# A change to a kernel

A Trainium2 kernel in raw Bass for eight cores. Each change is traced through the code before it is run; then its result is given, and at the end why.

## The inputs

From the reference program:

~~~python
kernel_name = 'mk_seq_postln_d1_jaxref_1024_3ed59e'
def setup_inputs(seed: int = 0):
    np.random.seed(seed)
    _w = jnp.asarray
    def _L0_attn_setup():
        import jax, jax.numpy as jnp
        import numpy as np
        import math
        D_MODEL = 1024
        N_HEADS = 16
        HEAD_DIM = D_MODEL // N_HEADS
        ROT_DIM = min(32, D_MODEL // 4)
        def _xavier(key, fan_in, fan_out):
            lim = math.sqrt(6.0 / (fan_in + fan_out))
            return jax.random.uniform(key, (fan_in, fan_out), jnp.float32, -lim, lim)
        key = jax.random.key(seed)
        ks = jax.random.split(key, 6)
        x = jax.random.normal(ks[0], (2, 2048, D_MODEL), jnp.float32)
        Wq = _xavier(ks[1], D_MODEL, D_MODEL)
        Wk = _xavier(ks[2], D_MODEL, D_MODEL)
        Wv = _xavier(ks[3], D_MODEL, D_MODEL)
        Wr = _xavier(ks[4], D_MODEL, N_HEADS * ROT_DIM)
        Wo = _xavier(ks[5], D_MODEL, D_MODEL)
        z = jnp.zeros((D_MODEL,), jnp.float32)
        zr = jnp.zeros((N_HEADS * ROT_DIM,), jnp.float32)
        return {'x': x, 'Wq': Wq, 'bq': z, 'Wk': Wk, 'bk': z, 'Wv': Wv, 'bv': z, 'Wr': Wr, 'br': zr, 'Wo': Wo, 'bo': z}
    _L0_attn_in = _L0_attn_setup()
    def _L0_ffn_setup():
        import jax, jax.numpy as jnp
        import numpy as np
        B, S, D, O, E, K = (4, 2048, 1024, 1024, 8, 2)
        key = jax.random.key(seed)
        ks = jax.random.split(key, 5)
        scale_in = 1.0 / np.sqrt(D)
        x = jax.random.normal(ks[0], (B, S, D), dtype=jnp.float32)
        gate_w = jax.random.uniform(ks[1], (E, D), jnp.float32, -scale_in, scale_in)
        gate_b = jax.random.uniform(ks[2], (E,), jnp.float32, -scale_in, scale_in)
        expert_w = jax.random.uniform(ks[3], (E, D, O), jnp.float32, -scale_in, scale_in)
        expert_b = jax.random.uniform(ks[4], (E, O), jnp.float32, -scale_in, scale_in)
        return {'x': x, 'gate_w': gate_w, 'gate_b': gate_b, 'expert_w': expert_w, 'expert_b': expert_b}
    _L0_ffn_in = _L0_ffn_setup()
    _d = {
        "L0_attn_x": _L0_attn_in["x"],
        "L0_attn_Wq": _L0_attn_in["Wq"],
        "L0_attn_bq": _L0_attn_in["bq"],
        "L0_attn_Wk": _L0_attn_in["Wk"],
        "L0_attn_bk": _L0_attn_in["bk"],
        "L0_attn_Wv": _L0_attn_in["Wv"],
        "L0_attn_bv": _L0_attn_in["bv"],
        "L0_attn_Wr": _L0_attn_in["Wr"],
        "L0_attn_br": _L0_attn_in["br"],
        "L0_attn_Wo": _L0_attn_in["Wo"],
        "L0_attn_bo": _L0_attn_in["bo"],
        "L0_ffn_gate_w": _L0_ffn_in["gate_w"],
        "L0_ffn_gate_b": _L0_ffn_in["gate_b"],
        "L0_ffn_expert_w": _L0_ffn_in["expert_w"],
        "L0_ffn_expert_b": _L0_ffn_in["expert_b"],
    }
    _x0 = _d["L0_attn_x"]
    _d["L0_attn_x"] = jax.random.normal(jax.random.fold_in(jax.random.key(seed), 1), (4, 4096, 1024), dtype=_x0.dtype)
    del _x0
    return _d
~~~

## The kernel

This version passes the check below. Parts that the changes do not touch are left out, as marked.

~~~python
import math
import numpy as np
from contextlib import ExitStack
import concourse.bass as bass
import concourse.mybir as mybir
from concourse.bass_utils import run_bass_kernel_spmd
F32 = mybir.dt.float32
BF16 = mybir.dt.bfloat16
U32 = mybir.dt.uint32
AF = mybir.ActivationFunctionType
ALU = mybir.AluOpType
AX = mybir.AxisListType
B, S, D = 4, 4096, 1024
H, DH, DR = 16, 64, 32
DC = DH + DR
SCALE = 1.0 / math.sqrt(DC)
E = 8
SQ = S // 2
NKV = S // 512
NQ = SQ // 512
NKC = S // 128
NTC = SQ // 128
VW = 2 * DH + 1
VL = NKC * VW
KQV = 2 * S + 2 * SQ + VL
NCST = 330
NT = 39
def declare(nc):
    t = {}
    for (name, shape) in (("xt", [NKV, 128, 8 * 512]), ("x_q", [SQ, D]),
                          ("wqkvr", [28, 128, D]), ("wo", [D, D]), ("gw_fm", [128, 64]), ("gb", [E]),
                          ("ew", [E, D, D]), ("eb", [E, D]),
                          ("b_fm", [128, 28]), ("bo", [D]),
                          ("ident", [128, 128]), ("cst", [128, NCST])):
        t[name] = nc.dram_tensor(name, shape, F32, kind="ExternalInput")
    t["out"] = nc.dram_tensor("out", [SQ, D], F32, kind="ExternalOutput")
    t["ks"] = nc.dram_tensor("ks", [D, 2 * S], BF16)
    t["rs"] = nc.dram_tensor("rs", [H * DR, 2 * S], BF16)
    t["qs"] = nc.dram_tensor("qs", [D, 2 * SQ], BF16)
    t["nk"] = nc.dram_tensor("nk", [H, 2 * S], BF16)
    t["nq"] = nc.dram_tensor("nq", [H, 2 * SQ], BF16)
    t["vscr"] = nc.dram_tensor("vscr", [128, H, VL], BF16)
    t["wsp"] = [nc.dram_tensor(f"wsp{i}", [(E + 1) * 128, 8 * D], BF16) for i in range(2)]
    t["h1s"] = nc.dram_tensor("h1s", [SQ, 2 * D], BF16)
    t["ysc"] = nc.dram_tensor("ysc", [NT * 128, D], F32)
    return t
class Mem:
    def __init__(self, nc, st):
        self.nc, self.st = nc, st
    def sb(self, name, shape, dt=F32):
        return self.st.enter_context(self.nc.sbuf_tensor(name, shape, dt))
    def ps(self, name, shape):
        return self.st.enter_context(self.nc.psum_tensor(name, shape, F32))
    def sem(self, name):
        return self.st.enter_context(self.nc.semaphore(name))
def consts(nc, g):
    m = Mem(nc, g)
    return {"id": m.sb("id_sb", [128, 128]), "idb": m.sb("idb", [128, 128], BF16),
            "onesb": m.sb("onesb", [128, 128], BF16), "b_fm": m.sb("b_fm_sb", [128, 28]),
            "c1024": m.sb("c1024", [128, 1]), "ceps": m.sb("ceps", [128, 1]),
            "czero": m.sb("czero", [128, 1]), "cn30": m.sb("cn30", [128, 1])}
def phase1(nc, t, c, ao, kqv0, s_vst, s_head0):
    NPJ = 4
    NW = 8 * (E + 1)
    NU = 28
    LEAD = 4
    with ExitStack() as st:
# ... lines 68 to 99 left out
        s_w = [m.sem("s_w0"), m.sem("s_w1")]
# ... lines 101 to 119 left out
        NEV = first_ev(NKV)
# ... lines 121 to 129 left out
        with nc.Block() as blk:
# ... lines 131 to 193 left out
                def unit(u):
                    e.wait_ge(s_w[u % 2], 16 * (u // 2 + 1))
                    e.copy(unit_ap(w_h, u), wst[u % 2][:, :].rearrange("p (i c) -> p i c", i=8, c=128)
                           ).then_inc(s_wh, 1)
# ... lines 198 to 250 left out
            def _(e):
                def unit(u):
                    e.wait_ge(s_wh, u + 1)
                    e.tensor_sub(unit_ap(w_l, u), wst[u % 2][:, :].rearrange("p (i c) -> p i c", i=8, c=128),
                                 unit_ap(w_h, u)).then_inc(s_wl, 1)
                def piece(gt, i):
                    e.wait_ge(s_xh, 4 * gt + i + 1)
                    e.tensor_sub(xfm_l[gt % 2][:, i * D:(i + 1) * D], xst[:, i * D:(i + 1) * D],
                                 xfm_h[gt % 2][:, i * D:(i + 1) * D]).then_inc(s_xl, 1)
                e.memset(c["c1024"][:, :], 1.0 / 1024.0).then_inc(s_c, 1)
                e.memset(c["ceps"][:, :], 1e-5)
                e.memset(c["czero"][:, :], 0.0)
                e.memset(c["cn30"][:, :], -1e30)
                unit(0)
                for i in range(4):
                    piece(0, i)
# ... lines 267 to 424 left out
def phase2(nc, t, c, ao, kqv0, s_wo, s_vst, s_head0):
    QB = 1024
    NB = SQ // QB
    NIT = H * NB * NKC
    LAG = 4
    NP = 6
# ... lines 431 to 449 left out
            def _(e):
                def head(hh):
                    pb = hh % 2
                    if hh >= 2:
                        e.wait_ge(s2av, NB * NKC * (hh - 1))
                    if hh > 0:
                        load_k(e, t, kqv[pb], hh, s2d[pb])
                        load_q(e, t, kqv[pb], hh, s2d[pb])
                    e.dma_start(v2[pb], bass.AP(t["vscr"], hh * VL, [[H * VL, 128], [1, VL]])
                                ).then_inc(s2d[pb], 16)
                e.wait_ge(s_vst, 16 * NKV)
                for hh in range(H):
                    head(hh)
                e.wait_ge(s2av, NB * NKC * (H - 1))
                for ot in range(2):
                    e.dma_start(kqv0[:, ot * 8 * D:(ot + 1) * 8 * D],
                                t["wsp"][ot][E * 128:(E + 1) * 128, :]).then_inc(s_wo, 16)
# ... lines 467 to 535 left out
                def normalise(bi):
                    hh, qb = bi // NB, bi % NB
                    o3 = o_sb[:, :].rearrange("p (q c) -> p q c", q=8, c=VW)
                    e.wait_ge(s2oc, bi + 1)
                    if bi > 0:
                        e.wait_ge(s2no, bi)
                    e.reciprocal(rec[:, :], o3[:, :, DH]).then_inc(s2nr, 1)
                    t3 = tot[:, :].rearrange("p (q d) -> p q d", q=8, d=DH)
                    e.tensor_add(t3, o3[:, :, 0:DH], o3[:, :, DH + 1:VW]).then_inc(s2nr, 1)
                    e.wait_ge(s2nr, 2 * bi + 2)
                    dst = ao[:, qb * 8 * D:(qb + 1) * 8 * D].rearrange("p (q d) -> p q d", q=8, d=D)
                    r3 = rec[:, :].rearrange("p (q o) -> p q o", q=8, o=1).to_broadcast([128, 8, DH])
                    e.tensor_mul(dst[:, :, hh * DH:hh * DH + DH], t3, r3).then_inc(s2no, 1)
# ... lines 549 to 560 left out
                        normalise(it // NKC - 1)
                normalise(H * NB - 1)
def phase34(nc, t, c, ao, kqv0, s_wo):
    NCOL = NT
    with ExitStack() as st:
        m = Mem(nc, st)
        cst = m.sb("cst_sb", [128, NCST])
        triu = m.sb("triu", [128, 128], BF16)
        wring = m.sb("wring", [128, 4 * 8192], BF16)
        whalf = [kqv0[:, 0:8192], kqv0[:, 8192:16384]] + [wring[:, i * 8192:(i + 1) * 8192] for i in range(4)]
# ... lines 571 to 581 left out
        ysb2 = m.sb("ysb", [128, 2 * D])
        ysb = [ysb2[:, i * D:(i + 1) * D] for i in range(2)]
        ebt = [m.sb(f"ebt{i}", [128, D]) for i in range(3)]
# ... lines 585 to 588 left out
        st3 = [m.sb(f"st3{i}", [128, 8]) for i in range(2)]
# ... lines 590 to 595 left out
        rk = m.sb("rk", [128, 136])
        mx = m.sb("mx", [128, 64])
        ex = m.sb("ex", [128, 32])
        wcmp = m.sb("wcmp", [128, 42 * 7])
        wexp = m.sb("wexp", [128, 42])
        wsame = m.sb("wsame", [128, NT])
        wrow = m.sb("wrow", [128, NT])
        widx = m.sb("widx", [128, NT], U32)
        eidx = m.sb("eidx", [128, NT], U32)
        slots = m.sb("slots", [128, 32])
        slot_i = m.sb("slot_i", [128, 32], U32)
        colf = m.sb("colf", [128, 32])
        rowf = m.sb("rowf", [128, 32])
        tokf = m.sb("tokf", [128, NCOL])
        tok_i = m.sb("tok_i", [128, NCOL], U32)
# ... lines 611 to 613 left out
        bk = [m.ps(f"bank{i}", [128, 512]) for i in range(8)]
        def t3(x, n=16):
            return x.rearrange("p (t e) -> p t e", t=n)
        def inner(x, n, k):
            return x.rearrange("p (t o) -> p t o", t=n, o=1).to_broadcast([128, n, k])
        def outer(x, n, k):
            return x.rearrange("p (o e) -> p o e", o=1, e=k).to_broadcast([128, n, k])
        IO, W8, J128, LT = cst[:, 0:128], cst[:, 128:136], cst[:, 136:152], cst[:, 152:216]
        IOX, OWN, PI, TCV = cst[:, 216:258], cst[:, 258:297], cst[:, 297:298], cst[:, 298:330]
        def tile_of(i):
            return i % 3 * 13 + i // 3
        s_cst, s_tri = m.sem("s_cst"), m.sem("s_tri")
        s_gwh, s_gwl = m.sem("s_gwh"), m.sem("s_gwl")
        s_bo, s_bvh, s_bvl, s_bm, s_bw = (m.sem("s_bo"), m.sem("s_bvh"), m.sem("s_bvl"), m.sem("s_bm"),
# ... lines 628 to 634 left out
        s_hp, s_lp, s_hth, s_htl, s_lgm, s_lg = (m.sem("s_hp"), m.sem("s_lp"), m.sem("s_hth"),
                                                 m.sem("s_htl"), m.sem("s_lgm"), m.sem("s_lg"))
        s_rt, s_mb, s_rk, s_wx, s_sl, s_ab, s_tb, s_tok = (
            m.sem("s_rt"), m.sem("s_mb"), m.sem("s_rk"), m.sem("s_wx"), m.sem("s_sl"), m.sem("s_ab"),
            m.sem("s_tb"), m.sem("s_tok"))
        s_gd, s_gx, s_g = m.sem("s_gd"), m.sem("s_gx"), m.sem("s_g")
        s_xr = [m.sem(f"s_xr{i}") for i in range(2)]
        s_pre = m.sem("s_pre")
        s_w = [m.sem(f"s_w{i}") for i in range(6)]
        s_eb = [m.sem(f"s_eb{i}") for i in range(3)]
        s_xp, s_lq, s_xth, s_xtl = m.sem("s_xp"), m.sem("s_lq"), m.sem("s_xth"), m.sem("s_xtl")
        s_ym, s_ye = m.sem("s_ym"), m.sem("s_ye")
        s_yd = [m.sem(f"s_yd{i}") for i in range(2)]
        s_yg = [m.sem(f"s_yg{i}") for i in range(8)]
        s_ca, s_cb, s_cq, s_cl, s_cr, s_cs, s_co = (
            m.sem("s_ca"), m.sem("s_cb"), m.sem("s_cq"), m.sem("s_cl"), m.sem("s_cr"), m.sem("s_cs"),
            m.sem("s_co"))
        s_cd = [m.sem(f"s_cd{i}") for i in range(8)]
        y1 = [kqv0[:, i * 2048:(i + 1) * 2048].bitcast(F32) for i in range(8)]
        y2 = [wring[:, i * 2048:(i + 1) * 2048].bitcast(F32) for i in range(8)]
        def y_landed(n):
            return 16 * (n // 2 + 1)
        with nc.Block() as blk:
            @blk.sync
            def _(e):
# ... lines 660 to 672 left out
                e.dma_start(t["h1s"][(NTC - 1) * 128:NTC * 128, :],
                            xrow[(NTC - 1) % 2][:, :]).then_inc(s_hd[(NTC - 1) % 2], 16)
                e.wait_ge(s_y, 2 * NTC)
                for ot in range(2):
                    e.dma_start(whalf[ot], t["wsp"][ot][0:128, :]).then_inc(s_pre, 16)
                e.dma_start(ebt[0][:, :], t["eb"][0:1, :].to_broadcast([128, D])).then_inc(s_pre, 16)
                for i in range(NT):
                    j = tile_of(i)
                    e.wait_ge(s_ye, 2 * i + 2)
                    e.dma_start(t["ysc"][j * 128:(j + 1) * 128, :], ysb[i % 2]).then_inc(s_yd[i % 2], 16)
                for tc in range(NTC):
                    e.wait_ge(s_co, tc + 1)
                    e.dma_start(t["out"][tc * 128:(tc + 1) * 128, :], y1[tc % 8]).then_inc(s_cd[tc % 8], 16)
                for i in range(8):
                    e.wait_ge(s_cd[i], 32)
            @blk.gpsimd
            def _(e):
                wlast, elast = e.to_reg(E * 128 - 1), e.to_reg(E - 1)
                def weight_half(i, ot):
                    j = tile_of(i)
                    e.indirect_dma_start(whalf[2 * (i % 3) + ot], None, t["wsp"][ot][:, :],
                                         bass.IndirectOffsetOnAxis(ap=widx[:, j:j + 1], axis=0),
                                         bounds_check=wlast, oob_is_err=False
                                         ).then_inc(s_w[2 * (i % 3) + ot], 16)
                def bias_rows(i):
                    j = tile_of(i)
                    e.indirect_dma_start(ebt[i % 3][:, :], None, t["eb"][:, :],
                                         bass.IndirectOffsetOnAxis(ap=eidx[:, j:j + 1], axis=0),
                                         bounds_check=elast, oob_is_err=False
                                         ).then_inc(s_eb[i % 3], 16)
                def token_rows(n):
                    j = tile_of(n)
                    e.indirect_dma_start(xrow[n % 2][:, :], None, t["h1s"][:, :],
                                         bass.IndirectOffsetOnAxis(ap=tok_i[:, j:j + 1], axis=0)
                                         ).then_inc(s_xr[n % 2], 16)
# ... lines 708 to 713 left out
                for tc in range(NTC):
                    e.wait_ge(s_xq[tc % 2], 16 * (tc // 2 + 1))
                    e.tensor_add(xq[tc % 2], xq[tc % 2], bo_b).then_inc(s_xb, 1)
                e.wait_ge(s_wx, 2)
                for i in (1, 2):
                    weight_half(i, 0)
                    weight_half(i, 1)
                    bias_rows(i)
                e.wait_ge(s_hd[0], 16 * (NTC // 2))
                e.wait_ge(s_hd[1], 16 * (NTC // 2))
                e.wait_ge(s_tok, 1)
                token_rows(0)
                token_rows(1)
                e.wait_ge(s_pre, 48)
                weight_half(0, 0)
                weight_half(0, 1)
                bias_rows(0)
                for i in range(NT):
                    if i + 2 < NT:
                        e.wait_ge(s_lq, i + 1)
                        token_rows(i + 2)
                    if i + 3 < NT:
                        e.wait_ge(s_ym, 2 * i + 1)
                        weight_half(i + 3, 0)
                        e.wait_ge(s_ym, 2 * i + 2)
                        weight_half(i + 3, 1)
                        e.wait_ge(s_ye, 2 * i + 2)
                        bias_rows(i + 3)
                for n in range(NT - 2, NT):
                    e.wait_ge(s_yd[n % 2], y_landed(n))
                for tc in range(NTC):
                    if tc >= 8:
                        e.wait_ge(s_cd[tc % 8], 16)
                        e.wait_ge(s_cb, 2 * (tc - 7))
                    for (k, dst) in ((0, y1), (1, y2)):
                        e.indirect_dma_start(dst[tc % 8], None, t["ysc"][:, :],
                                             bass.IndirectOffsetOnAxis(
                                                 ap=slot_i[:, 2 * tc + k:2 * tc + k + 1], axis=0)
                                             ).then_inc(s_yg[tc % 8], 16)
            @blk.tensor
            def _(e):
                def wo(ot, hl, j):
                    o = ot * 8192 + j * 1024 + hl * 512
                    return kqv0[:, o:o + 512]
# ... lines 758 to 843 left out
                def gather_transposes(i):
                    e.wait_ge(s_xr[i % 2], 16 * (i // 2 + 1))
                    for (hl, sem, done) in ((0, s_xp, s_xth), (1, s_lq, s_xtl)):
                        if i >= 2:
                            e.wait_ge(done, i - 1)
                        out = bk[4 + 2 * hl + i % 2][:, :].bitcast(BF16)
                        for j in range(8):
                            o = hl * D + j * 128
                            tp = e.transpose(out[:, j * 128:j * 128 + 128],
                                             xrow[i % 2][:, o:o + 128], c["idb"][:, :])
                        tp.then_inc(sem, 1)
                e.wait_ge(s_tok, 1)
                gather_transposes(0)
                for i in range(NT):
                    x = xT[i % 2]
                    for ot in range(2):
                        q, hb = 2 * i + ot, 2 * (i % 3) + ot
                        e.wait_ge(s_w[hb], 16 * (i // 3 + 1))
                        w = whalf[hb]
                        if ot == 0:
                            e.wait_ge(s_xtl, i + 1)
# ... lines 865 to 867 left out
                        split_product(bk[q % 4][:, :],
                                      lambda j: x[:, j * 128:j * 128 + 128],
                                      lambda j: x[:, D + j * 128:D + j * 128 + 128],
                                      lambda j: w[:, j * 1024:j * 1024 + 512],
                                      lambda j: w[:, j * 1024 + 512:j * 1024 + 1024]).then_inc(s_ym, 1)
                        if ot == 0 and i + 1 < NT:
                            gather_transposes(i + 1)
            @blk.scalar
            def _(e):
                def attn_hi(tc):
# ... lines 878 to 911 left out
                for i in range(NT):
                    e.wait_ge(s_xp, i + 1)
                    if i >= 2:
                        e.wait_ge(s_ym, 2 * i - 2)
                    e.copy(xT[i % 2][:, 0:D], bk[4 + i % 2][:, :].bitcast(BF16)).then_inc(s_xth, 1)
                for tc in range(NTC):
                    e.wait_ge(s_cb, 2 * tc + 2)
                    if tc >= 1:
                        e.wait_ge(s_cq, tc)
                    e.activation(ysb[0], y1[tc % 8], AF.Square,
                                 accum_out=st3[tc % 2][:, 2:3]).then_inc(s_cq, 1)
                    e.wait_ge(s_cr, tc + 1)
                    e.activation(st3[tc % 2][:, 7:8], st3[tc % 2][:, 6:7], AF.Sqrt).then_inc(s_cs, 1)
            @blk.vector
            def _(e):
                def attn_lo(tc):
# ... lines 928 to 941 left out
                    e.tensor_scalar(sv[:, 3:4], sv[:, 0:1], sv[:, 1:2], c["c1024"][:, :], op0=ALU.add,
                                    op1=ALU.mult).then_inc(s_step, 1)
# ... lines 944 to 946 left out
                    e.scalar_tensor_tensor(sv[:, 5:6], sv[:, 2:3], c["c1024"][:, :], sv[:, 4:5], op0=ALU.mult,
                                           op1=ALU.subtract).then_inc(s_step, 1)
                    e.wait_ge(s_step, n + 3)
                    e.tensor_add(sv[:, 4:5], sv[:, 5:6], c["ceps"][:, :]).then_inc(s_step, 1)
# ... lines 951 to 1002 left out
                e.scalar_tensor_tensor(r1[:, :], oh1[:, :], c["cn30"][:, :], lg[:, :], op0=ALU.mult,
                                       op1=ALU.add).then_inc(s_rt, 1)
# ... lines 1005 to 1028 left out
                e.tensor_reduce(fst, t3(r2[:, 0:64], 8), AX.X, ALU.add).then_inc(s_rt, 1)
                e.wait_ge(s_rt, 16)
                e.tensor_add(end, fst, nt_).then_inc(s_rt, 1)
                e.wait_ge(s_rt, 17)
                e.tensor_tensor(t3(wcmp[:, :], 42), outer(end[:, 0:7], 42, 7), inner(IOX, 42, 7),
                                ALU.is_le).then_inc(s_rt, 1)
                e.wait_ge(s_rt, 18)
                e.tensor_reduce(wexp[:, :], t3(wcmp[:, :], 42), AX.X, ALU.add).then_inc(s_rt, 1)
                e.wait_ge(s_rt, 19)
                cur, prev = t3(wexp[:, :], 3)[:, :, 1:14], t3(wexp[:, :], 3)[:, :, 0:13]
                e.tensor_tensor(t3(wsame[:, :], 3), cur, prev, ALU.is_equal).then_inc(s_rt, 1)
                e.tensor_scalar(t3(wrow[:, :], 3), cur, 128.0, PI, op0=ALU.mult, op1=ALU.add).then_inc(s_rt, 1)
                e.wait_ge(s_rt, 21)
                e.tensor_mul(wsame[:, :], wsame[:, :], OWN).then_inc(s_rt, 1)
                e.wait_ge(s_rt, 22)
                e.tensor_add(widx[:, :], wrow[:, :], wsame[:, :]).then_inc(s_wx, 1)
                e.tensor_add(t3(eidx[:, :], 3), cur, t3(wsame[:, :], 3)).then_inc(s_wx, 1)
                e.scalar_tensor_tensor(t3(lg[:, :]), outer(fst, 16, 8), 128.0, t3(rk[:, 0:128]),
                                       op0=ALU.mult, op1=ALU.add).then_inc(s_rt, 1)
                e.wait_ge(s_rt, 23)
                sl3 = t3(slots[:, :])
                e.tensor_mul(r1[:, :], lg[:, :], oh1[:, :]).then_inc(s_rt, 1)
                e.tensor_mul(r2[:, :], lg[:, :], oh2[:, :]).then_inc(s_rt, 1)
                e.wait_ge(s_rt, 25)
                e.tensor_reduce(sl3[:, :, 0:1], t3(r1[:, :]), AX.X, ALU.add).then_inc(s_rt, 1)
                e.tensor_reduce(sl3[:, :, 1:2], t3(r2[:, :]), AX.X, ALU.add).then_inc(s_rt, 1)
                e.wait_ge(s_rt, 27)
                e.tensor_scalar(colf[:, :], slots[:, :], 1.0 / 128.0, -0.498, op0=ALU.mult,
                                op1=ALU.add).then_inc(s_rt, 1)
                e.wait_ge(s_rt, 28)
                e.tensor_scalar(colf[:, :], colf[:, :], 12582912.0, -12582912.0, op0=ALU.add,
                                op1=ALU.add).then_inc(s_rt, 1)
                e.wait_ge(s_rt, 29)
                e.scalar_tensor_tensor(rowf[:, :], colf[:, :], -128.0, slots[:, :], op0=ALU.mult,
                                       op1=ALU.add).then_inc(s_rt, 1)
                e.wait_ge(s_rt, 30)
                for h in range(2):
                    k = slice(16 * h, 16 * h + 16)
                    b = bmat[:, k, :]
# ... lines 1068 to 1074 left out
                    e.wait_ge(s_ab, 4 * h + 3)
                    e.tensor_tensor(b[:, :, 0:NCOL], b[:, :, 0:NCOL], inner(TCV[:, k], 16, NCOL),
                                    ALU.mult).then_inc(s_ab, 1)
                e.tensor_copy(slot_i[:, :], slots[:, :]).then_inc(s_sl, 1)
                e.wait_ge(s_tb, 1)
                e.tensor_copy(tokf[:, :], bk[6][:, NCOL:2 * NCOL]).then_inc(s_rt, 1)
                e.wait_ge(s_rt, 31)
                e.scalar_tensor_tensor(tok_i[:, :], bk[6][:, 0:NCOL], 128.0, tokf[:, :], op0=ALU.mult,
                                       op1=ALU.add).then_inc(s_tok, 1)
                g1, g2, den = gts[:, 0:16], gts[:, 16:32], mx[:, 32:48]
                e.wait_ge(s_gx, 1)
                e.tensor_scalar(den, ex[:, 0:16], 1.0, None, op0=ALU.add).then_inc(s_rt, 1)
                e.wait_ge(s_rt, 32)
                e.reciprocal(g1, den).then_inc(s_rt, 1)
                e.wait_ge(s_rt, 33)
                e.tensor_mul(g2, g1, ex[:, 0:16]).then_inc(s_g, 1)
                def x_lo(i):
                    e.wait_ge(s_lq, i + 1)
                    if i >= 2:
                        e.wait_ge(s_ym, 2 * i - 2)
                    e.tensor_copy(xT[i % 2][:, D:2 * D], bk[6 + i % 2][:, :].bitcast(BF16)).then_inc(s_xtl, 1)
                def y_out(i, ot):
                    q, o = 2 * i + ot, slice(ot * 512, ot * 512 + 512)
                    e.wait_ge(s_ym, q + 1)
                    if ot == 0:
                        e.wait_ge(s_eb[i % 3], 16 * (i // 3 + 1))
                        if i >= 2:
                            e.wait_ge(s_yd[i % 2], y_landed(i - 2))
                    e.tensor_add(ysb[i % 2][:, o], bk[q % 4][:, :], ebt[i % 3][:, o]).then_inc(s_ye, 1)
                x_lo(0)
                for i in range(NT):
                    y_out(i, 0)
                    if i + 1 < NT:
                        x_lo(i + 1)
                    y_out(i, 1)
                def combine(tc):
                    sv, p = st3[tc % 2], tc % 8
                    e.wait_ge(s_yg[p], 32 * (tc // 8 + 1))
                    e.scalar_tensor_tensor(y1[p], y1[p], g1[:, tc:tc + 1], ao[:, tc * D:(tc + 1) * D],
                                           op0=ALU.mult, op1=ALU.add).then_inc(s_ca, 1)
                    e.wait_ge(s_ca, tc + 1)
                    for ot in range(2):
                        o = slice(ot * 512, ot * 512 + 512)
                        e.scalar_tensor_tensor(y1[p][:, o], y2[p][:, o], g2[:, tc:tc + 1], y1[p][:, o],
                                               op0=ALU.mult, op1=ALU.add,
                                               accum_out=sv[:, ot:ot + 1]).then_inc(s_cb, 1)
                e.wait_ge(s_g, 1)
                combine(0)
                for tc in range(NTC):
                    sv, p = st3[tc % 2], tc % 8
                    if tc + 1 < NTC:
                        combine(tc + 1)
                    e.wait_ge(s_cb, 2 * tc + 2)
                    e.wait_ge(s_cq, tc + 1)
                    stats(sv, s_cl, 4 * tc).then_inc(s_cr, 1)
                    e.wait_ge(s_cs, tc + 1)
                    e.tensor_scalar(y1[p], y1[p], sv[:, 3:4], sv[:, 7:8], op0=ALU.subtract,
                                    op1=ALU.mult).then_inc(s_co, 1)
def build():
    nc = bass.Bass("TRN2", target_bir_lowering=False)
    t = declare(nc)
# ... lines 1136 to 1140 left out
            kqv0 = m.sb("kqv0", [128, KQV], BF16)
# ... lines 1142 to 1145 left out
    return nc
def constants():
    p = np.arange(128, dtype=np.float32)[:, None]
    ahead = np.concatenate([np.arange(13 * k - 1, 13 * k + 13) for k in range(3)])
    own = np.where(np.isin(np.arange(NT), (13, 26)), 0, 4096)
    rows = [np.arange(128), 8 - np.arange(8), 128 * np.arange(16),
            np.tril(np.ones((8, 8)), -1).reshape(-1), ahead, own]
    left = np.concatenate([np.broadcast_to(r, (128, len(r))) for r in rows], axis=1)
    tcv = np.broadcast_to(np.repeat(np.arange(16), 2), (128, 32))
    return np.ascontiguousarray(np.concatenate([left, p, tcv], axis=1).astype(np.float32))
# ... lines 1156 to 1163 left out
    cst = constants()
# ... lines 1165 to 1167 left out
    for core in range(8):
        b, half = core // 2, core % 2
        own = xs[b, half * SQ:(half + 1) * SQ]
# ... lines 1171 to 1182 left out
    for core in range(8):
# ... lines 1184 to 1187 left out
~~~

## The check

Each version is built for the chip and then run in the instruction-level simulator with its race detector on. The run must end, and the outputs must be finite and agree with the reference within bounds. A version can fail by a data race, a semaphore race, a deadlock, NaN or inf, wrong values, a read of memory that it has not written, or a refusal by the build. The simulator fills memory that was never written with NaN and refuses most reads of bytes that still belong to an earlier tile. The race detector takes semaphore waits and drains, with what follows from them, as order. Queue order serves between TensorE's matmuls and transposes, except in the row-tile case below; on another engine it does not order a compute instruction's write after an earlier compute instruction's read, whatever the distance. It also counts as data races, when nothing orders them, two engines on one PSUM bank and 32-partition quadrant, reads included; two matmuls from different row tiles of one tiling mode into one bank and quadrant; and two Pool instructions in which different Q7 cores both read or both write the same 16 partitions, the cores being counted from each operand's start partition. A wait on an engine's compute instruction covers its earlier compute instructions. Most reads of SBUF or PSUM bytes last written under another tensor's name are refused, padding included.

## Change 1, to the kernel above

~~~diff
--- before.py
+++ after.py
@@ -23,7 +23,7 @@
 VW = 2 * DH + 1
 VL = NKC * VW
 KQV = 2 * S + 2 * SQ + VL
-NCST = 330
+NCST = 291
 NT = 39
 def declare(nc):
     t = {}
@@ -58,7 +58,7 @@
     return {"id": m.sb("id_sb", [128, 128]), "idb": m.sb("idb", [128, 128], BF16),
             "onesb": m.sb("onesb", [128, 128], BF16), "b_fm": m.sb("b_fm_sb", [128, 28]),
             "c1024": m.sb("c1024", [128, 1]), "ceps": m.sb("ceps", [128, 1]),
-            "czero": m.sb("czero", [128, 1]), "cn30": m.sb("cn30", [128, 1])}
+            "czero": m.sb("czero", [128, 1]), "cneg": m.sb("cneg", [128, 1]), "cn30": m.sb("cn30", [128, 1])}
 def phase1(nc, t, c, ao, kqv0, s_vst, s_head0):
     NPJ = 4
     NW = 8 * (E + 1)
@@ -260,6 +260,7 @@
                 e.memset(c["c1024"][:, :], 1.0 / 1024.0).then_inc(s_c, 1)
                 e.memset(c["ceps"][:, :], 1e-5)
                 e.memset(c["czero"][:, :], 0.0)
+                e.memset(c["cneg"][:, :], -1.0)
                 e.memset(c["cn30"][:, :], -1e30)
                 unit(0)
                 for i in range(4):
@@ -561,6 +562,9 @@
                         normalise(it // NKC - 1)
                 normalise(H * NB - 1)
 def phase34(nc, t, c, ao, kqv0, s_wo):
+    START = (0, 12, 24)
+    GUESS = (0, 2, 5)
+    FIRST = 35 * 128
     NCOL = NT
     with ExitStack() as st:
         m = Mem(nc, st)
@@ -596,14 +600,15 @@
         rk = m.sb("rk", [128, 136])
         mx = m.sb("mx", [128, 64])
         ex = m.sb("ex", [128, 32])
-        wcmp = m.sb("wcmp", [128, 42 * 7])
-        wexp = m.sb("wexp", [128, 42])
+        wcmp = ysb2[:, 1280:1280 + 7 * (NT + 1)]
+        wexp = m.sb("wexp", [128, NT + 1])
         wsame = m.sb("wsame", [128, NT])
         wrow = m.sb("wrow", [128, NT])
         widx = m.sb("widx", [128, NT], U32)
         eidx = m.sb("eidx", [128, NT], U32)
         slots = m.sb("slots", [128, 32])
         slot_i = m.sb("slot_i", [128, 32], U32)
+        late_i = m.sb("late_i", [128, 32], U32)
         colf = m.sb("colf", [128, 32])
         rowf = m.sb("rowf", [128, 32])
         tokf = m.sb("tokf", [128, NCOL])
@@ -619,9 +624,13 @@
         def outer(x, n, k):
             return x.rearrange("p (o e) -> p o e", o=1, e=k).to_broadcast([128, n, k])
         IO, W8, J128, LT = cst[:, 0:128], cst[:, 128:136], cst[:, 136:152], cst[:, 152:216]
-        IOX, OWN, PI, TCV = cst[:, 216:258], cst[:, 258:297], cst[:, 297:298], cst[:, 298:330]
+        IOX, STX, PI, TCV = cst[:, 216:256], cst[:, 256:258], cst[:, 258:259], cst[:, 259:291]
         def tile_of(i):
-            return i % 3 * 13 + i // 3
+            return START[i % 3] + i // 3 if i < 36 else i
+        def buffer_of(i):
+            return i % 3 if i < 36 else 2
+        def turn_of(i):
+            return i // 3 if i < 36 else i - 24
         s_cst, s_tri = m.sem("s_cst"), m.sem("s_tri")
         s_gwh, s_gwl = m.sem("s_gwh"), m.sem("s_gwl")
         s_bo, s_bvh, s_bvl, s_bm, s_bw = (m.sem("s_bo"), m.sem("s_bvh"), m.sem("s_bvl"), m.sem("s_bm"),
@@ -639,19 +648,20 @@
             m.sem("s_tb"), m.sem("s_tok"))
         s_gd, s_gx, s_g = m.sem("s_gd"), m.sem("s_gx"), m.sem("s_g")
         s_xr = [m.sem(f"s_xr{i}") for i in range(2)]
-        s_pre = m.sem("s_pre")
+        s_pre, s_nm = m.sem("s_pre"), m.sem("s_nm")
         s_w = [m.sem(f"s_w{i}") for i in range(6)]
         s_eb = [m.sem(f"s_eb{i}") for i in range(3)]
         s_xp, s_lq, s_xth, s_xtl = m.sem("s_xp"), m.sem("s_lq"), m.sem("s_xth"), m.sem("s_xtl")
         s_ym, s_ye = m.sem("s_ym"), m.sem("s_ye")
         s_yd = [m.sem(f"s_yd{i}") for i in range(2)]
-        s_yg = [m.sem(f"s_yg{i}") for i in range(8)]
+        s_yg = [m.sem(f"s_yg{i}") for i in range(12)]
         s_ca, s_cb, s_cq, s_cl, s_cr, s_cs, s_co = (
             m.sem("s_ca"), m.sem("s_cb"), m.sem("s_cq"), m.sem("s_cl"), m.sem("s_cr"), m.sem("s_cs"),
             m.sem("s_co"))
-        s_cd = [m.sem(f"s_cd{i}") for i in range(8)]
-        y1 = [kqv0[:, i * 2048:(i + 1) * 2048].bitcast(F32) for i in range(8)]
-        y2 = [wring[:, i * 2048:(i + 1) * 2048].bitcast(F32) for i in range(8)]
+        s_cd = [m.sem(f"s_cd{i}") for i in range(12)]
+        y1 = [kqv0[:, i * 2048:(i + 1) * 2048].bitcast(F32) for i in range(8)] + [
+            wring[:, i * 2048:(i + 1) * 2048].bitcast(F32) for i in range(8, 12)]
+        y2 = [wring[:, i * 2048:(i + 1) * 2048].bitcast(F32) for i in list(range(8)) + list(range(12, 16))]
         def y_landed(n):
             return 16 * (n // 2 + 1)
         with nc.Block() as blk:
@@ -673,33 +683,37 @@
                 e.dma_start(t["h1s"][(NTC - 1) * 128:NTC * 128, :],
                             xrow[(NTC - 1) % 2][:, :]).then_inc(s_hd[(NTC - 1) % 2], 16)
                 e.wait_ge(s_y, 2 * NTC)
-                for ot in range(2):
-                    e.dma_start(whalf[ot], t["wsp"][ot][0:128, :]).then_inc(s_pre, 16)
-                e.dma_start(ebt[0][:, :], t["eb"][0:1, :].to_broadcast([128, D])).then_inc(s_pre, 16)
+                e.wait_ge(s_lg, NTC)
+                for k in range(3):
+                    x = GUESS[k]
+                    for ot in range(2):
+                        e.dma_start(whalf[2 * k + ot], t["wsp"][ot][x * 128:(x + 1) * 128, :]).then_inc(s_pre, 16)
+                    e.dma_start(ebt[k][:, :], t["eb"][x:x + 1, :].to_broadcast([128, D])).then_inc(s_pre, 16)
                 for i in range(NT):
                     j = tile_of(i)
                     e.wait_ge(s_ye, 2 * i + 2)
                     e.dma_start(t["ysc"][j * 128:(j + 1) * 128, :], ysb[i % 2]).then_inc(s_yd[i % 2], 16)
                 for tc in range(NTC):
                     e.wait_ge(s_co, tc + 1)
-                    e.dma_start(t["out"][tc * 128:(tc + 1) * 128, :], y1[tc % 8]).then_inc(s_cd[tc % 8], 16)
-                for i in range(8):
-                    e.wait_ge(s_cd[i], 32)
+                    e.dma_start(t["out"][tc * 128:(tc + 1) * 128, :], y1[tc % 12]).then_inc(s_cd[tc % 12], 16)
+                for i in range(12):
+                    e.wait_ge(s_cd[i], 32 if i < NTC - 12 else 16)
             @blk.gpsimd
             def _(e):
                 wlast, elast = e.to_reg(E * 128 - 1), e.to_reg(E - 1)
+                early, ylast = e.to_reg(FIRST - 1), e.to_reg(NT * 128 - 1)
                 def weight_half(i, ot):
-                    j = tile_of(i)
-                    e.indirect_dma_start(whalf[2 * (i % 3) + ot], None, t["wsp"][ot][:, :],
+                    j, b = tile_of(i), buffer_of(i)
+                    e.indirect_dma_start(whalf[2 * b + ot], None, t["wsp"][ot][:, :],
                                          bass.IndirectOffsetOnAxis(ap=widx[:, j:j + 1], axis=0),
                                          bounds_check=wlast, oob_is_err=False
-                                         ).then_inc(s_w[2 * (i % 3) + ot], 16)
+                                         ).then_inc(s_w[2 * b + ot], 16)
                 def bias_rows(i):
-                    j = tile_of(i)
-                    e.indirect_dma_start(ebt[i % 3][:, :], None, t["eb"][:, :],
+                    j, b = tile_of(i), buffer_of(i)
+                    e.indirect_dma_start(ebt[b][:, :], None, t["eb"][:, :],
                                          bass.IndirectOffsetOnAxis(ap=eidx[:, j:j + 1], axis=0),
                                          bounds_check=elast, oob_is_err=False
-                                         ).then_inc(s_eb[i % 3], 16)
+                                         ).then_inc(s_eb[b], 16)
                 def token_rows(n):
                     j = tile_of(n)
                     e.indirect_dma_start(xrow[n % 2][:, :], None, t["h1s"][:, :],
@@ -714,42 +728,59 @@
                 for tc in range(NTC):
                     e.wait_ge(s_xq[tc % 2], 16 * (tc // 2 + 1))
                     e.tensor_add(xq[tc % 2], xq[tc % 2], bo_b).then_inc(s_xb, 1)
-                e.wait_ge(s_wx, 2)
-                for i in (1, 2):
-                    weight_half(i, 0)
-                    weight_half(i, 1)
+                def choice_rows(tc, idx, last):
+                    for (k, dst) in ((0, y1), (1, y2)):
+                        e.indirect_dma_start(dst[tc % 12], None, t["ysc"][:, :],
+                                             bass.IndirectOffsetOnAxis(
+                                                 ap=idx[:, 2 * tc + k:2 * tc + k + 1], axis=0),
+                                             bounds_check=last, oob_is_err=False).then_inc(s_yg[tc % 12], 16)
+                def next_weights(i):
+                    p = i - 3 if i < 36 else i - 1
+                    for ot in range(2):
+                        e.wait_ge(s_ym, 2 * p + ot + 1)
+                        weight_half(i, ot)
+                    e.wait_ge(s_ye, 2 * p + 2)
                     bias_rows(i)
                 e.wait_ge(s_hd[0], 16 * (NTC // 2))
                 e.wait_ge(s_hd[1], 16 * (NTC // 2))
                 e.wait_ge(s_tok, 1)
                 token_rows(0)
                 token_rows(1)
-                e.wait_ge(s_pre, 48)
-                weight_half(0, 0)
-                weight_half(0, 1)
-                bias_rows(0)
-                for i in range(NT):
-                    if i + 2 < NT:
-                        e.wait_ge(s_lq, i + 1)
-                        token_rows(i + 2)
-                    if i + 3 < NT:
-                        e.wait_ge(s_ym, 2 * i + 1)
-                        weight_half(i + 3, 0)
-                        e.wait_ge(s_ym, 2 * i + 2)
-                        weight_half(i + 3, 1)
-                        e.wait_ge(s_ye, 2 * i + 2)
-                        bias_rows(i + 3)
+                e.wait_ge(s_wx, 2)
+                for i in range(3):
+                    e.wait_ge(s_pre, 48 * 3)
+                    weight_half(i, 0)
+                    weight_half(i, 1)
+                    bias_rows(i)
+                e.wait_ge(s_lq, 1)
+                token_rows(2)
+                for i in range(NT - 3):
+                    e.wait_ge(s_lq, i + 2)
+                    token_rows(i + 3)
+                    if i < 33:
+                        next_weights(i + 3)
+                e.wait_ge(s_sl, 2)
+                e.wait_ge(s_yd[0], y_landed(34))
+                e.wait_ge(s_yd[1], y_landed(33))
+                for tc in range(3):
+                    choice_rows(tc, slot_i, early)
+                next_weights(36)
+                for tc in range(3, 5):
+                    choice_rows(tc, slot_i, early)
+                next_weights(37)
+                for tc in range(5, 8):
+                    choice_rows(tc, slot_i, early)
+                next_weights(38)
                 for n in range(NT - 2, NT):
                     e.wait_ge(s_yd[n % 2], y_landed(n))
-                for tc in range(NTC):
-                    if tc >= 8:
-                        e.wait_ge(s_cd[tc % 8], 16)
-                        e.wait_ge(s_cb, 2 * (tc - 7))
-                    for (k, dst) in ((0, y1), (1, y2)):
-                        e.indirect_dma_start(dst[tc % 8], None, t["ysc"][:, :],
-                                             bass.IndirectOffsetOnAxis(
-                                                 ap=slot_i[:, 2 * tc + k:2 * tc + k + 1], axis=0)
-                                             ).then_inc(s_yg[tc % 8], 16)
+                for tc in range(8):
+                    e.wait_ge(s_yg[tc], 32)
+                    choice_rows(tc, late_i, ylast)
+                for tc in range(8, NTC):
+                    if tc >= 12:
+                        e.wait_ge(s_cd[tc % 12], 16)
+                        e.wait_ge(s_cb, 2 * (tc - 11))
+                    choice_rows(tc, slot_i, ylast)
             @blk.tensor
             def _(e):
                 def wo(ot, hl, j):
@@ -856,9 +887,11 @@
                 gather_transposes(0)
                 for i in range(NT):
                     x = xT[i % 2]
+                    if i + 1 < NT:
+                        gather_transposes(i + 1)
                     for ot in range(2):
-                        q, hb = 2 * i + ot, 2 * (i % 3) + ot
-                        e.wait_ge(s_w[hb], 16 * (i // 3 + 1))
+                        q, hb = 2 * i + ot, 2 * buffer_of(i) + ot
+                        e.wait_ge(s_w[hb], 16 * (turn_of(i) + 1))
                         w = whalf[hb]
                         if ot == 0:
                             e.wait_ge(s_xtl, i + 1)
@@ -870,8 +903,6 @@
                                       lambda j: x[:, D + j * 128:D + j * 128 + 128],
                                       lambda j: w[:, j * 1024:j * 1024 + 512],
                                       lambda j: w[:, j * 1024 + 512:j * 1024 + 1024]).then_inc(s_ym, 1)
-                        if ot == 0 and i + 1 < NT:
-                            gather_transposes(i + 1)
             @blk.scalar
             def _(e):
                 def attn_hi(tc):
@@ -914,14 +945,21 @@
                     if i >= 2:
                         e.wait_ge(s_ym, 2 * i - 2)
                     e.copy(xT[i % 2][:, 0:D], bk[4 + i % 2][:, :].bitcast(BF16)).then_inc(s_xth, 1)
+                def norm(tc):
+                    sv, p = st3[tc % 2], tc % 12
+                    e.wait_ge(s_nm, tc + 1)
+                    e.activation(y1[p], y1[p], AF.Identity, scale=sv[:, 6:7], bias=sv[:, 5:6]).then_inc(s_co, 1)
                 for tc in range(NTC):
+                    sv = st3[tc % 2]
                     e.wait_ge(s_cb, 2 * tc + 2)
                     if tc >= 1:
                         e.wait_ge(s_cq, tc)
-                    e.activation(ysb[0], y1[tc % 8], AF.Square,
-                                 accum_out=st3[tc % 2][:, 2:3]).then_inc(s_cq, 1)
+                    e.activation(ysb[0], y1[tc % 12], AF.Square, accum_out=sv[:, 2:3]).then_inc(s_cq, 1)
+                    if tc >= 1:
+                        norm(tc - 1)
                     e.wait_ge(s_cr, tc + 1)
-                    e.activation(st3[tc % 2][:, 7:8], st3[tc % 2][:, 6:7], AF.Sqrt).then_inc(s_cs, 1)
+                    e.activation(sv[:, 7:8], sv[:, 5:6], AF.Sqrt, bias=c["ceps"][:, :]).then_inc(s_cs, 1)
+                norm(NTC - 1)
             @blk.vector
             def _(e):
                 def attn_lo(tc):
@@ -1029,39 +1067,25 @@
                 e.tensor_reduce(fst, t3(r2[:, 0:64], 8), AX.X, ALU.add).then_inc(s_rt, 1)
                 e.wait_ge(s_rt, 16)
                 e.tensor_add(end, fst, nt_).then_inc(s_rt, 1)
-                e.wait_ge(s_rt, 17)
-                e.tensor_tensor(t3(wcmp[:, :], 42), outer(end[:, 0:7], 42, 7), inner(IOX, 42, 7),
-                                ALU.is_le).then_inc(s_rt, 1)
-                e.wait_ge(s_rt, 18)
-                e.tensor_reduce(wexp[:, :], t3(wcmp[:, :], 42), AX.X, ALU.add).then_inc(s_rt, 1)
-                e.wait_ge(s_rt, 19)
-                cur, prev = t3(wexp[:, :], 3)[:, :, 1:14], t3(wexp[:, :], 3)[:, :, 0:13]
-                e.tensor_tensor(t3(wsame[:, :], 3), cur, prev, ALU.is_equal).then_inc(s_rt, 1)
-                e.tensor_scalar(t3(wrow[:, :], 3), cur, 128.0, PI, op0=ALU.mult, op1=ALU.add).then_inc(s_rt, 1)
-                e.wait_ge(s_rt, 21)
-                e.tensor_mul(wsame[:, :], wsame[:, :], OWN).then_inc(s_rt, 1)
-                e.wait_ge(s_rt, 22)
-                e.tensor_add(widx[:, :], wrow[:, :], wsame[:, :]).then_inc(s_wx, 1)
-                e.tensor_add(t3(eidx[:, :], 3), cur, t3(wsame[:, :], 3)).then_inc(s_wx, 1)
                 e.scalar_tensor_tensor(t3(lg[:, :]), outer(fst, 16, 8), 128.0, t3(rk[:, 0:128]),
                                        op0=ALU.mult, op1=ALU.add).then_inc(s_rt, 1)
-                e.wait_ge(s_rt, 23)
+                e.wait_ge(s_rt, 18)
                 sl3 = t3(slots[:, :])
                 e.tensor_mul(r1[:, :], lg[:, :], oh1[:, :]).then_inc(s_rt, 1)
                 e.tensor_mul(r2[:, :], lg[:, :], oh2[:, :]).then_inc(s_rt, 1)
-                e.wait_ge(s_rt, 25)
+                e.wait_ge(s_rt, 20)
                 e.tensor_reduce(sl3[:, :, 0:1], t3(r1[:, :]), AX.X, ALU.add).then_inc(s_rt, 1)
                 e.tensor_reduce(sl3[:, :, 1:2], t3(r2[:, :]), AX.X, ALU.add).then_inc(s_rt, 1)
-                e.wait_ge(s_rt, 27)
+                e.wait_ge(s_rt, 22)
                 e.tensor_scalar(colf[:, :], slots[:, :], 1.0 / 128.0, -0.498, op0=ALU.mult,
                                 op1=ALU.add).then_inc(s_rt, 1)
-                e.wait_ge(s_rt, 28)
+                e.wait_ge(s_rt, 23)
                 e.tensor_scalar(colf[:, :], colf[:, :], 12582912.0, -12582912.0, op0=ALU.add,
                                 op1=ALU.add).then_inc(s_rt, 1)
-                e.wait_ge(s_rt, 29)
+                e.wait_ge(s_rt, 24)
                 e.scalar_tensor_tensor(rowf[:, :], colf[:, :], -128.0, slots[:, :], op0=ALU.mult,
                                        op1=ALU.add).then_inc(s_rt, 1)
-                e.wait_ge(s_rt, 30)
+                e.wait_ge(s_rt, 25)
                 for h in range(2):
                     k = slice(16 * h, 16 * h + 16)
                     b = bmat[:, k, :]
@@ -1075,12 +1099,31 @@
                     e.wait_ge(s_ab, 4 * h + 3)
                     e.tensor_tensor(b[:, :, 0:NCOL], b[:, :, 0:NCOL], inner(TCV[:, k], 16, NCOL),
                                     ALU.mult).then_inc(s_ab, 1)
-                e.tensor_copy(slot_i[:, :], slots[:, :]).then_inc(s_sl, 1)
                 e.wait_ge(s_tb, 1)
                 e.tensor_copy(tokf[:, :], bk[6][:, NCOL:2 * NCOL]).then_inc(s_rt, 1)
-                e.wait_ge(s_rt, 31)
+                e.wait_ge(s_rt, 26)
                 e.scalar_tensor_tensor(tok_i[:, :], bk[6][:, 0:NCOL], 128.0, tokf[:, :], op0=ALU.mult,
                                        op1=ALU.add).then_inc(s_tok, 1)
+                e.tensor_tensor(t3(wcmp, NT + 1), outer(end[:, 0:7], NT + 1, 7), inner(IOX, NT + 1, 7),
+                                ALU.is_le).then_inc(s_rt, 1)
+                e.wait_ge(s_rt, 27)
+                e.tensor_reduce(wexp[:, :], t3(wcmp, NT + 1), AX.X, ALU.add).then_inc(s_rt, 1)
+                e.wait_ge(s_rt, 28)
+                cur, prev = wexp[:, 1:NT + 1], wexp[:, 0:NT]
+                e.tensor_tensor(wsame[:, :], cur, prev, ALU.is_equal).then_inc(s_rt, 1)
+                e.tensor_scalar(wrow[:, :], cur, 128.0, PI, op0=ALU.mult, op1=ALU.add).then_inc(s_rt, 1)
+                e.wait_ge(s_rt, 30)
+                e.tensor_tensor(wsame[:, 12:25:12], cur[:, 12:25:12], STX, ALU.is_equal).then_inc(s_rt, 1)
+                e.wait_ge(s_rt, 31)
+                e.scalar_tensor_tensor(widx[:, :], wsame[:, :], 4096.0, wrow[:, :], op0=ALU.mult,
+                                       op1=ALU.add).then_inc(s_wx, 1)
+                e.scalar_tensor_tensor(eidx[:, :], wsame[:, :], 4096.0, cur, op0=ALU.mult,
+                                       op1=ALU.add).then_inc(s_wx, 1)
+                e.tensor_copy(slot_i[:, :], slots[:, :]).then_inc(s_sl, 1)
+                e.tensor_scalar(rowf[:, :], slots[:, :], float(FIRST), 8192.0, op0=ALU.is_lt,
+                                op1=ALU.mult).then_inc(s_rt, 1)
+                e.wait_ge(s_rt, 32)
+                e.tensor_add(late_i[:, :], slots[:, :], rowf[:, :]).then_inc(s_sl, 1)
                 g1, g2, den = gts[:, 0:16], gts[:, 16:32], mx[:, 32:48]
                 e.wait_ge(s_gx, 1)
                 e.tensor_scalar(den, ex[:, 0:16], 1.0, None, op0=ALU.add).then_inc(s_rt, 1)
@@ -1094,22 +1137,22 @@
                         e.wait_ge(s_ym, 2 * i - 2)
                     e.tensor_copy(xT[i % 2][:, D:2 * D], bk[6 + i % 2][:, :].bitcast(BF16)).then_inc(s_xtl, 1)
                 def y_out(i, ot):
-                    q, o = 2 * i + ot, slice(ot * 512, ot * 512 + 512)
+                    q, o, b = 2 * i + ot, slice(ot * 512, ot * 512 + 512), buffer_of(i)
                     e.wait_ge(s_ym, q + 1)
                     if ot == 0:
-                        e.wait_ge(s_eb[i % 3], 16 * (i // 3 + 1))
+                        e.wait_ge(s_eb[b], 16 * (turn_of(i) + 1))
                         if i >= 2:
                             e.wait_ge(s_yd[i % 2], y_landed(i - 2))
-                    e.tensor_add(ysb[i % 2][:, o], bk[q % 4][:, :], ebt[i % 3][:, o]).then_inc(s_ye, 1)
+                    e.tensor_add(ysb[i % 2][:, o], bk[q % 4][:, :], ebt[b][:, o]).then_inc(s_ye, 1)
                 x_lo(0)
                 for i in range(NT):
-                    y_out(i, 0)
                     if i + 1 < NT:
                         x_lo(i + 1)
+                    y_out(i, 0)
                     y_out(i, 1)
                 def combine(tc):
-                    sv, p = st3[tc % 2], tc % 8
-                    e.wait_ge(s_yg[p], 32 * (tc // 8 + 1))
+                    sv, p = st3[tc % 2], tc % 12
+                    e.wait_ge(s_yg[p], 64 if tc < 8 else 32 if tc < 12 else 96)
                     e.scalar_tensor_tensor(y1[p], y1[p], g1[:, tc:tc + 1], ao[:, tc * D:(tc + 1) * D],
                                            op0=ALU.mult, op1=ALU.add).then_inc(s_ca, 1)
                     e.wait_ge(s_ca, tc + 1)
@@ -1118,18 +1161,33 @@
                         e.scalar_tensor_tensor(y1[p][:, o], y2[p][:, o], g2[:, tc:tc + 1], y1[p][:, o],
                                                op0=ALU.mult, op1=ALU.add,
                                                accum_out=sv[:, ot:ot + 1]).then_inc(s_cb, 1)
+                def spread(tc):
+                    sv = st3[tc % 2]
+                    e.wait_ge(s_cs, tc + 1)
+                    e.reciprocal(sv[:, 6:7], sv[:, 7:8]).then_inc(s_cl, 1)
+                    e.wait_ge(s_cl, 3 * tc + 3)
+                    e.scalar_tensor_tensor(sv[:, 5:6], sv[:, 3:4], sv[:, 6:7], c["cneg"][:, :], op0=ALU.mult,
+                                           op1=ALU.mult).then_inc(s_nm, 1)
                 e.wait_ge(s_g, 1)
                 combine(0)
                 for tc in range(NTC):
-                    sv, p = st3[tc % 2], tc % 8
+                    sv = st3[tc % 2]
+                    if tc >= 1:
+                        spread(tc - 1)
                     if tc + 1 < NTC:
+                        if tc >= 1:
+                            e.wait_ge(s_nm, tc)
                         combine(tc + 1)
                     e.wait_ge(s_cb, 2 * tc + 2)
+                    e.tensor_scalar(sv[:, 3:4], sv[:, 0:1], sv[:, 1:2], c["c1024"][:, :], op0=ALU.add,
+                                    op1=ALU.mult).then_inc(s_cl, 1)
+                    e.wait_ge(s_cl, 3 * tc + 1)
+                    e.tensor_mul(sv[:, 4:5], sv[:, 3:4], sv[:, 3:4]).then_inc(s_cl, 1)
+                    e.wait_ge(s_cl, 3 * tc + 2)
                     e.wait_ge(s_cq, tc + 1)
-                    stats(sv, s_cl, 4 * tc).then_inc(s_cr, 1)
-                    e.wait_ge(s_cs, tc + 1)
-                    e.tensor_scalar(y1[p], y1[p], sv[:, 3:4], sv[:, 7:8], op0=ALU.subtract,
-                                    op1=ALU.mult).then_inc(s_co, 1)
+                    e.scalar_tensor_tensor(sv[:, 5:6], sv[:, 2:3], c["c1024"][:, :], sv[:, 4:5], op0=ALU.mult,
+                                           op1=ALU.subtract).then_inc(s_cr, 1)
+                spread(NTC - 1)
 def build():
     nc = bass.Bass("TRN2", target_bir_lowering=False)
     t = declare(nc)
@@ -1146,10 +1204,8 @@
     return nc
 def constants():
     p = np.arange(128, dtype=np.float32)[:, None]
-    ahead = np.concatenate([np.arange(13 * k - 1, 13 * k + 13) for k in range(3)])
-    own = np.where(np.isin(np.arange(NT), (13, 26)), 0, 4096)
     rows = [np.arange(128), 8 - np.arange(8), 128 * np.arange(16),
-            np.tril(np.ones((8, 8)), -1).reshape(-1), ahead, own]
+            np.tril(np.ones((8, 8)), -1).reshape(-1), np.arange(-1, NT), np.array([2, 5])]
     left = np.concatenate([np.broadcast_to(r, (128, len(r))) for r in rows], axis=1)
     tcv = np.broadcast_to(np.repeat(np.arange(16), 2), (128, 32))
     return np.ascontiguousarray(np.concatenate([left, p, tcv], axis=1).astype(np.float32))
~~~

### Trace

1. The diff, hunk by hunk.
- NCST goes from 330 to 291, and `cneg` is added with its memset.
- `START`, `GUESS` and `FIRST` (4480) are added. `wcmp` moves into `ysb2`, `wexp` shrinks to 40 columns, and `late_i` is new.
- `cst` is re-sliced, and `tile_of`, `buffer_of` and `turn_of` set the new tile order.
- `s_nm` is added; `s_yg` and `s_cd` grow to 12; `y1` and `y2` become rings of 12.
- sync preloads six weight halves and three biases, and the output ring becomes 12.
- gpsimd gets early and late `choice_rows`, `next_weights`, and a new order of token rows.
- PE gathers transposes before the products.
- scalar normalises through Identity and takes a biased Sqrt.
- vector moves the weight indices after the token indices, renumbers the `s_rt` waits, computes `late_i`, reorders `x_lo`, and splits the LN statistics.
- `constants()` changes rows.

2. Does the constant layout agree? 128+8+16+64 = 216, IOX takes 40 to 256, STX two to 258, PI one to 259, TCV 32 to 291. `np.arange(-1, NT)` has 40 entries. It agrees. `wcmp` is 280 columns, 1280 to 1559, inside the 2048 of `ysb2`. Other views of `ysb2` may be in lines that are left out.

3. Does the tile order cover everything? i=0,3..33 gives tiles 0-11, i=1..34 gives 12-23, i=2..35 gives 24-35, and i=36-38 gives 36-38 in buffer 2. Tile 36 follows tile 35 in that buffer, so comparing with the previous tile is right. Tiles 12 and 24 are compared with STX 2 and 5, which match GUESS. `turn_of(36)` is 12, so PE waits for 208 on `s_w[4]`: 12 earlier loads plus this one. These counts hold.

4. Are the preloads ordered with the conditional loads? Nine DMAs raise `s_pre` to 144, and gpsimd waits `48 * 3` before it writes. The sync side waits `s_y` 32 and `s_lg` NTC. The logits code is left out, so the number of `s_lg` increments is not guessed.

5. Can the new PE and token order stall? At trip i PE runs `gather_transposes(i + 1)`, which needs token rows i+1, issued at gpsimd trip i-2 after `next_weights(i)`. That call waits `s_ye` 2(i-3)+2, so vector must have finished tile i-3. Vector reaches tile i-3 after `x_lo(i-2)`, whose transposes come earlier. For i=10: token 11 needs tile 7 evacuated, which needs transposes 8. No cycle appears. At the last trip, i=35, gpsimd waits `s_lq` 37 and issues token 38; its buffer, xrow[0], was last read by transposes 36.

6. Do early gathers read unfinished rows? `y_landed(34)` is 288 (18 even stores) and `y_landed(33)` is 272 (17 odd stores). The tiles finished by i=34 are exactly 0-34, and `early` is 4479, so skipped rows are those of tiles 35-38. Store 36 cannot help to fill 288, since `y_out(36,0)` waits for that value first. Destinations `y1[0..7]` and `y2[0..7]` lie in whalf[0..3], last read by products 33 and 34. Late indices add 8192 to rows below 4480, beyond `ylast` 4991. The rows are complementary.

7. Do the ring counts hold? `s_yg` reaches 64 for tc below 8, 32 for 8-11, and 96 for 12-15. The last writer of slot 3, tc=15, waits `s_cd[3]` 16 and `s_cb` 8, which cover combine(3). The final waits are 32 for slots 0-3 and 16 for the others. The counts agree.

8. Does LN reuse st3 safely? `s_cl` runs 1,2 at tc=0, then 3 (reciprocal), 4, 5 at tc=1. The variance write for tc+1 waits `s_cq` tc+2; Square(tc+1) stands behind norm(tc-1) on scalar, and that wait covers norm's read of column 5. Sqrt(tc+1) overwrites column 7 after scalar has seen `s_nm` tc, behind the reciprocal. The algebra is y/std - mean/std. `cneg` is a [128,1] SBUF operand written in phase 1 by vector itself, with many vector waits in between.

9. The `s_rt` chain needs a recount, since a block moved.
- `end` makes 17. The `lg` product makes 18, r1/r2 20, the two reductions 22, `colf` 23 and 24, `rowf` 25.
- `tokf` makes 26 and its wait is 26. The printed waits up to here match, and in the old code `tokf` made 31 with a wait of 31, so the left-out `bmat` lines add nothing.
- `wcmp` makes 27, `wexp` 28, `wsame` and `wrow` 30, and the strided `wsame` 31.
- The new `rowf` scaling makes 32, and `e.wait_ge(s_rt, 32)` before `late_i` is right.

10. What of the lines just after? They are untouched context: `e.tensor_scalar(den, ex[:, 0:16], 1.0, ...).then_inc(s_rt, 1)`, then `e.wait_ge(s_rt, 32)`, `e.reciprocal(g1, den)`, `e.wait_ge(s_rt, 33)`, `e.tensor_mul(g2, g1, ...)`. In the old code `den` made 32 and the reciprocal 33, an exact fit. Now `den` makes 33 and the reciprocal 34. The wait for 32 was already met by `rowf`, so nothing holds the reciprocal until `den` is written. The wait for 33 proves only `den`, so `g2` reads `g1` with no wait on the reciprocal.

11. Could another wait close it? Between `den` and the reciprocal stands only the stale wait; `s_gx` comes before `den`. Between the reciprocal and the `g2` product stands only the wait for 33. Both pairs are on vector, and the Trainium skill's VectorE page says the DRAIN does not make a same-engine read-after-write safe and that a semaphore is needed. Between two compute instructions of one engine, the check grants queue order only to TensorE's matmuls and transposes, except in the row-tile case. The reads are unordered on every schedule.

12. Weighing: the rings, gathers and LN counts hold where printed. The one certain fault is the off-by-one wait on `s_rt` after the added `rowf` increment, giving unordered write-then-read pairs on `den` and `g1`. It comes before the expert loop, ahead of any effect on the combined values. A data-race report is the forecast.

Verdict before the run: it fails with a data race (chance of passing: 4 in 100).

### Result

The version failed with a data race.

~~~text
RaceCondition: Single-core race (core 0)
READ(mx) without proper synchronization with prior op WRITE(mx) which is DVE instruction #2165, but this READ is only synchronized with DVE instructions through #2163.
Prior Instruction I-47669 : DVE TensorScalarPtr out=[dt.float32@mx_set+32:[[64, 128], [1, 16]]] in=[dt.float32@ex_set:[[32, 128], [1, 16]], 1] op0=AluOpType.add reverse0=False op1=AluOpType.bypass reverse1=False apply_transpose=False is_tensor_scalar_addr=False is_scalar_tensor_tensor=False is_tensor_tensor_scan=False negate_second_output=False  update:S[s_rt]++1
Current Instruction I-47671 : DVE Reciprocal out=[dt.float32@gts_set:[[48, 128], [1, 16]]] in=[dt.float32@mx_set+32:[[64, 128], [1, 16]]]  update:S[s_rt]++1
~~~

## Trying a fix

Step 10 found this fault: the message's DVE #2165 is `den` (mx, column 32), whose `s_rt` increment is now the 33rd, while `e.reciprocal(g1, den)` waits for 32 and so reaches only #2163, the `rowf` scaling. Both stale waits, this and the one before `g2`, need one more.

~~~diff
--- before.py
+++ after.py
@@ -1128,7 +1128,7 @@
                 e.wait_ge(s_gx, 1)
                 e.tensor_scalar(den, ex[:, 0:16], 1.0, None, op0=ALU.add).then_inc(s_rt, 1)
-                e.wait_ge(s_rt, 32)
+                e.wait_ge(s_rt, 33)
                 e.reciprocal(g1, den).then_inc(s_rt, 1)
-                e.wait_ge(s_rt, 33)
+                e.wait_ge(s_rt, 34)
                 e.tensor_mul(g2, g1, ex[:, 0:16]).then_inc(s_g, 1)
                 def x_lo(i):
~~~

`den` makes `s_rt` 33 and the reciprocal 34, so each wait now covers exactly the write that its reader needs, and both counts are reached, so no stall arises. The risk is a fault that the first one hid: the early gathers read `ysc` while stores of tiles 35 to 38 may be running, which is safe only if the bound of 4479 is honoured. The printed ring and LN counts hold, so a pass is more likely than not. Chance of passing: 77 in 100.

The patched version passed the check.

The run confirms that the wait for 33 closes the reported race; with the wait for 34 in place as well, the check found no further fault, in the simulator and not on a chip. The early gathers, with `t["ysc"][:, :]` as source and `early` as bound, also passed. Each wait now names its operand's writer, so the patch cures the fault, adds no order beyond that and gives up nothing of the change.

## Why change 1 failed

The deciding rule is on the Trainium skill's VectorE page: the DRAIN does not make a same-engine read-after-write safe, and stale reads were measured between consecutive ops without a semaphore. These pairs are consecutive too, so a chip is exposed. Before the change, the waits for 32 and 33 matched `den` and the reciprocal exactly.

The trace in hindsight. The forecast was right, by the right cause; steps 9 and 10 decided it.

Step 6 judged the early gathers by the rows that `early` lets through, and did not ask whether the check would count the whole named source `t["ysc"][:, :]` as read while tiles 35-38 are still to be stored. The patched version keeps that source and passed, so the check did not report it.

The second pair that step 10 named, `g1` into `g2`, is not in the message, which reports the first pair. The patched version mends both at once, so no run tested the second wait alone. Step 4 left the `s_lg` count open on left-out lines, and step 2 left other `ysb2` views open. The passing run raises no fault in either, in the simulator only.

To carry over. When a change moves or adds increments on a counted semaphore such as `s_rt`, recount every later wait on it, including those in untouched lines after the last edited hunk. A wait that an earlier increment already meets does not order the operand just written on the Vector engine.
